# A change to a kernel

A Trainium2 kernel in Tile for eight cores. Each change is traced through the code before it is run; then its result is given, and at the end why.

## The inputs

From the reference program:

~~~python
kernel_name = 'mk_cond_resid_d1_seqx_r2_e96b3f'
_drawn_inputs = setup_float32
def setup_float32(seed: int=0):
    np.random.seed(seed)
    _w = jnp.asarray
    def _rec_inputs():
        import jax
        import jax.numpy as jnp
        _rk = jax.random.key(0)
        x = -0.0003929 + 0.9999 * jax.random.normal(jax.random.fold_in(_rk, 1), (128, 128, 512), jnp.float32)
        _lenS = 128 - jax.random.randint(jax.random.fold_in(_rk, 7), (128,), 0, max(1, 128 // 4) + 1, jnp.int32)
        _lenS2 = 128 - jax.random.randint(jax.random.fold_in(_rk, 8), (128,), 0, max(1, 128 // 4) + 1, jnp.int32)
        cond_2048 = 0.00782532 + 1.00527 * jax.random.normal(jax.random.fold_in(_rk, 11), (128, 1024), jnp.float32)
        return (x, cond_2048)
    x, cond_2048 = _rec_inputs()
    def _L0_cond_setup():
        import jax, jax.numpy as jnp
        import numpy as np
        B, S, D_MODEL, D_INNER, D_STATE = (4, 2048, 512, 1024, 16)
        key = jax.random.key(0)
        ks = jax.random.split(key, 12)
        inp = {'x': jax.random.normal(ks[0], (B, S, D_MODEL), jnp.float32), 't_emb': jax.random.normal(ks[1], (B, D_INNER), jnp.float32), 'W_in': jax.random.normal(ks[2], (2 * D_INNER, D_MODEL), jnp.float32) * 0.02, 'W_conv': jax.random.normal(ks[3], (D_INNER, 1, 4), jnp.float32) * 0.1, 'b_conv': jnp.zeros((D_INNER,), jnp.float32), 'ln_g': jnp.ones((D_INNER,), jnp.float32), 'ln_b': jnp.zeros((D_INNER,), jnp.float32), 'W_xproj': jax.random.normal(ks[4], (3 * D_STATE, D_INNER), jnp.float32) * 0.02, 'W_dt': jax.random.normal(ks[5], (D_STATE, D_STATE), jnp.float32) * 0.01, 'b_dt': jax.random.uniform(ks[6], (D_STATE,), jnp.float32) * 0.1, 'A_log': jax.random.normal(ks[7], (D_STATE,), jnp.float32) * 0.1, 'D': jnp.ones((D_INNER,), jnp.float32) * 0.1, 'W_out': jax.random.normal(ks[8], (D_MODEL, D_INNER), jnp.float32) * 0.02}
        return inp
    _L0_cond_all = _L0_cond_setup()
    _L0_cond_in = {k: v for k, v in _L0_cond_all.items() if k in ('W_in', 'W_conv', 'b_conv', 'ln_g', 'ln_b', 'W_xproj', 'W_dt', 'b_dt', 'A_log', 'D', 'W_out')}
    del _L0_cond_all
    return {'x': x, 'cond_2048': cond_2048, 'L0_cond_W_in': _L0_cond_in['W_in'], 'L0_cond_W_conv': _L0_cond_in['W_conv'], 'L0_cond_b_conv': _L0_cond_in['b_conv'], 'L0_cond_ln_g': _L0_cond_in['ln_g'], 'L0_cond_ln_b': _L0_cond_in['ln_b'], 'L0_cond_W_xproj': _L0_cond_in['W_xproj'], 'L0_cond_W_dt': _L0_cond_in['W_dt'], 'L0_cond_b_dt': _L0_cond_in['b_dt'], 'L0_cond_A_log': _L0_cond_in['A_log'], 'L0_cond_D': _L0_cond_in['D'], 'L0_cond_W_out': _L0_cond_in['W_out']}
def setup_float32(seed=0):
    import zlib
    import numpy as np
    out = dict(_drawn_inputs(seed))
    spreads = {'L0_cond_b_conv': (0.0, 0.1),
     'L0_cond_ln_g': (1.0, 0.2),
     'L0_cond_ln_b': (0.0, 0.1),
     'L0_cond_D': (0.10000000149011612, 0.6)}
    factors = {'L0_cond_W_dt': 34.564, 'L0_cond_b_dt': 27.367, 'L0_cond_A_log': 8.0}
    for name, (base, spread) in spreads.items():
        noise = np.random.default_rng([zlib.crc32(name.encode()), seed]).standard_normal(out[name].shape)
        drawn = base * np.exp(spread * noise) if base else spread * noise
        out[name] = jnp.asarray(drawn.astype(out[name].dtype))
    for name, factor in factors.items():
        out[name] = (out[name] * factor).astype(out[name].dtype)
    return out
def setup_inputs():
    return {k: jnp.asarray(v).astype(jnp.bfloat16) for k, v in setup_float32(0).items()}
~~~

## The kernel

This version passes the check below.

~~~python
from contextlib import ExitStack
import ml_dtypes
import numpy as np
import concourse.bass as bass
from concourse import mybir
from concourse.dve_ops import TENSOR_ADD_SAT
F32 = mybir.dt.float32
F16 = mybir.dt.float16
BF16 = mybir.dt.bfloat16
ACT = mybir.ActivationFunctionType
ALU = mybir.AluOpType
NB = 16
S = 128
DM = 512
DI = 1024
TB = 16
NK = S // TB
PREFIX = "L0_cond_"
def input_shard_spec():
    eight = ("core_a", "core_b", "hbm")
    return {"x": (eight, None, None), "cond_2048": (eight, None)}
def _constants():
    p = np.arange(128)
    j, tq, b = p // 32, (p // 8) % 4, p % 8
    t = tq * 4 + j
    dp = np.zeros((128, 4, 128), np.float16)
    for s in range(4):
        dp[(p + 32 * s) % 128, s, p] = 1
    pi = np.zeros((128, 128), np.float32)
    pi[p, t * 8 + b] = 1
    m48 = np.zeros((128, 48), np.float32)
    m48[:32, :32] = np.eye(32)
    rep = np.zeros((128, 128), np.float32)
    rep[p[:16], :] = (np.arange(128)[None, :] % 16 == np.arange(16)[:, None])
    first = [("idb", np.eye(128)), ("piT", pi.T)]
    half = [
        ("dp", dp.reshape(128, 512)),
        ("mtok", b[:, None] == np.arange(8)),
        ("rt", t[:, None] == np.arange(16)),
        ("mbd", (p // 16)[:, None] == np.arange(8)),
        ("mt4", tq[:, None] == np.arange(4)),
        ("m32", (p % 32)[:, None] == np.arange(32)),
    ]
    brain = [
        ("pi", pi),
        ("m48", m48),
        ("rep", rep),
    ]
    return first, half, brain
def kernel(tc, ins, outs):
    nc = tc.nc
    ctx = ExitStack()
    with ctx:
        _body(ctx, tc, nc, ins, outs)
def _body(ctx, tc, nc, ins, outs):
    x, cond = ins["x"], ins["cond_2048"]
    W = {k[len(PREFIX):]: v for k, v in ins.items() if k.startswith(PREFIX)}
    out = outs[0]
    cst = ctx.enter_context(tc.sbuf_pool(name="cst", bufs=1))
    wrk = ctx.enter_context(tc.sbuf_pool(name="wrk", bufs=2))
    hp = ctx.enter_context(tc.sbuf_pool(name="hp", bufs=16))
    pu = ctx.enter_context(tc.psum_pool(name="pu", bufs=3))
    pb = ctx.enter_context(tc.psum_pool(name="pb", bufs=2))
    C = {}
    parts3 = _constants()
    def load_const(i, nm, dt, npdt, eng):
        arr = np.concatenate([np.asarray(v, np.float32) for _, v in parts3[i]], axis=1).astype(npdt)
        t_ = cst.tile(list(arr.shape), dt, name="k_" + nm)
        eng.dma_start(out=t_[:], in_=nc.inline_tensor(arr, name="c_" + nm)[:])
        o = 0
        for n, v in parts3[i]:
            C[n] = t_[:, o:o + v.shape[1]]
            o += v.shape[1]
    early = [True]
    flip = [0]
    def bank(dtype=F32):
        n = 512 if dtype == F32 else 1024
        if early[0]:
            flip[0] += 1
            if flip[0] % 5 > 1:
                return pu.tile([128, 2 * n], dtype, name="u", tag="u")[:, 0:n]
        return pb.tile([128, n], dtype, name="bank", tag="bank")[:, :]
    WT = []
    def fetch_win(r):
        wt = hp.tile([128, 2, DM], BF16, name="wt", tag="h0", bufs=16)
        nc.sync.dma_start(out=wt[:], in_=W["W_in"][r * 128:(r + 2) * 128, :].rearrange("(a p) d -> p a d", p=128))
        WT.append((r, wt))
    ones = hp.tile([128, 128], F16, name="ones", tag="h1", bufs=16)
    nc.vector.memset(ones[:], 1.0)
    gb = cst.tile([128, DI], BF16, name="gb")
    nc.vector.memset(gb[:], 0.0)
    half = cst.tile([128, 2], F32, name="half")
    nc.vector.memset(half[:], 0.5)
    warm = cst.tile([128, 2], F32, name="warm")
    load_const(0, "ci", BF16, ml_dtypes.bfloat16, nc.sync)
    idb = C["idb"]
    wcr = hp.tile([8, 512], BF16, name="wcr", tag="h1", bufs=16)
    nc.scalar.dma_start(out=wcr[:], in_=W["W_conv"][:, :, :].rearrange("(o p) a q -> o (p a q)", p=128))
    load_const(1, "ch", F16, np.float16, nc.gpsimd)
    dp = C["dp"].rearrange("p (s n) -> p s n", s=4)
    fetch_win(0)
    xs = [wrk.tile([128, 2, DM], BF16, name="x", tag="x", bufs=5)]
    xq = x[:, :, :].rearrange("(g b) t d -> b t g d", g=2)
    for b, eng in enumerate((nc.scalar, nc.gpsimd, nc.sync, nc.scalar, nc.gpsimd, nc.sync, nc.scalar, nc.gpsimd)):
        eng.dma_start(out=xs[0][b::8, :, :], in_=xq[b, 0:TB])
    fetch_win(2)
    cnd = hp.tile([16, DI], BF16, name="cnd", tag="h1", bufs=16)
    nc.gpsimd.dma_start(out=cnd[:], in_=cond[:, :])
    vrow = hp.tile([24, 128], BF16, name="vrow", tag="h1", bufs=16)
    for i, n in enumerate(("ln_g", "ln_b", "b_conv")):
        nc.scalar.dma_start(out=vrow[8 * i:8 * i + 8, :], in_=W[n][:].rearrange("(o p) -> o p", p=128))
    nc.scalar.activation(warm[:], half[:], ACT.Silu)
    fetch_win(4)
    fetch_win(6)
    load_const(2, "cb", BF16, ml_dtypes.bfloat16, nc.sync)
    wx = hp.tile([48, DI], BF16, name="wx", tag="h1", bufs=16)
    nc.sync.dma_start(out=wx[:], in_=W["W_xproj"][:, :])
    nc.sync.dma_start(out=C["m48"][32:48, 32:48], in_=W["W_dt"][:, :].rearrange("a b -> b a"), allow_slow_non_contiguous=True)
    small = cst.tile([16, 2], BF16, name="small")
    nc.sync.dma_start(out=small[:, 0:1], in_=W["b_dt"][:].unsqueeze(1), allow_slow_non_contiguous=True)
    nc.sync.dma_start(out=small[:, 1:2], in_=W["A_log"][:].unsqueeze(1), allow_slow_non_contiguous=True)
    nc.gpsimd.dma_start(out=gb[16:17, :], in_=W["ln_g"][:].unsqueeze(0))
    nc.gpsimd.dma_start(out=gb[17:18, :], in_=W["ln_b"][:].unsqueeze(0))
    winT = cst.tile([128, 4, 2 * DI], BF16, name="winT")
    woutT = cst.tile([128, 8, DM], BF16, name="woutT")
    dbc = cst.tile([128, DI], BF16, name="dbc")
    nc.gpsimd.dma_start(out=dbc[:], in_=W["D"][:].partition_broadcast(128))
    xdr = [nc.dram_tensor(f"xrel{k}", [2, 128, DM], BF16) for k in range(NK)]
    def relay_x(k):
        if k < NK:
            for g in range(2):
                nc.sync.dma_start(out=xdr[k][g].rearrange("(t b) d -> b t d", b=8), in_=x[g * 8:g * 8 + 8, k * TB:(k + 1) * TB, :])
    def load_x(k):
        t_ = wrk.tile([128, 2, DM], BF16, name="x", tag="x", bufs=5)
        nc.sync.dma_start(out=t_[:], in_=xdr[k][:, :, :].rearrange("g p d -> p g d"))
        xs.append(t_)
    relay_x(1)
    wp = cst.tile([128, 8, 49], F16, name="wp")
    nc.vector.memset(wp[:], 1.0)
    zero16 = cst.tile([128, 16], F32, name="zero16")
    nc.vector.memset(zero16[:], 0.0)
    minus1 = cst.tile([128, 2, 16], F32, name="minus1")
    nc.vector.memset(minus1[:], -1.0)
    xr = cst.tile([128, 8, 2, 19, 8], F16, name="xr")
    nc.gpsimd.memset(xr[:, :, :, 0:3, :].rearrange("p c g t b -> p (c g) (t b)"), 0.0)
    NW = 2
    WYs, MSs = [], []
    for i in range(NW):
        ms = cst.tile([128, 2, 128], F16, name=f"ms{i}")
        nc.gpsimd.memset(ms[:], 0.0)
        MSs.append(ms)
        wy = cst.tile([128, 2, 16, 32], F16, name=f"wy{i}")
        nc.gpsimd.memset(wy[:], 0.0)
        WYs.append(wy)
    hzero = hp.tile([128, DI], F16, name="h", tag="h1", bufs=16)
    nc.gpsimd.memset(hzero[:], 0.0)
    cvec = cst.tile([128, 56], F32, name="cvec")
    lng, lnb, bcv = cvec[:, 0:8], cvec[:, 8:16], cvec[:, 16:24]
    teT = cst.tile([128, 8, 2, 8], F32, name="teT")
    diagw = cst.tile([128, 8, 4, 128], F16, name="diagw")
    dg = cst.tile([128, 8, 128], F16, name="dg")
    mt4 = cst.tile([128, 4], F32, name="mt4")
    wraw = cst.tile([128, 8, 48], F16, name="wraw")
    srow = cst.tile([128, 2, 48], F32, name="srow")
    bda = cst.tile([128, 2], F32, name="bda")
    bB = hp.tile([128, 8, 128], F16, name="bB", tag="h1", bufs=16)
    def turn_win():
        r, wt = WT.pop(0)
        pt = bank(BF16)
        for a in range(2):
            for kd in range(4):
                nc.tensor.transpose(pt[:, (kd * 2 + a) * 128:(kd * 2 + a + 1) * 128], wt[:, a, kd * 128:(kd + 1) * 128], idb)
        if early[0] and r % 4:
            nc.vector.tensor_copy(out=winT[:, :, r * 128:(r + 2) * 128], in_=pt.rearrange("p (k c) -> p k c", k=4))
        else:
            nc.scalar.copy(out=winT[:, :, r * 128:(r + 2) * 128], in_=pt.rearrange("p (k c) -> p k c", k=4))
    def warm_up():
        ps = bank()
        for _ in range(9):
            nc.tensor.matmul(ps, lhsT=ones[:], rhs=ones[:].unsqueeze(1).to_broadcast([128, 4, 128]), start=True, stop=True)
    def taps():
        pt = bank(BF16)
        for q in range(4):
            nc.tensor.transpose(pt[:, 8 * q:8 * q + 8], wcr[:].rearrange("o (p q) -> o q p", q=4)[:, q, :], idb[0:8, 0:8])
        nc.vector.tensor_copy(out=cvec[:, 24:56], in_=pt[:, 0:32])
    def diagonals(c):
        for q in range(4):
            nc.vector.tensor_scalar(out=diagw[:, c, q, :], in0=dp[:, 0, :], scalar1=cvec[:, 24 + q * 8 + c:25 + q * 8 + c], scalar2=None, op0=ALU.mult)
    def embedding():
        pt = bank(BF16)
        for c in range(8):
            nc.tensor.transpose(pt[:, 16 * c:16 * c + 16], cnd[:, c * 128:(c + 1) * 128], idb[0:16, 0:16])
        nc.vector.tensor_copy(out=teT[:].rearrange("p c g b -> p (c g b)"), in_=pt[:, 0:128])
    def vectors():
        pt = bank(BF16)
        nc.tensor.transpose(pt[:, 0:24], vrow[:], idb[0:24, 0:24])
        nc.vector.tensor_copy(out=cvec[:, 0:24], in_=pt[:, 0:24])
        nc.vector.tensor_copy(out=mt4[:], in_=C["mt4"])
        nc.gpsimd.tensor_copy(out=bB[:], in_=lnb.unsqueeze(2).to_broadcast([128, 8, 128]))
        for c in range(8):
            nc.gpsimd.tensor_tensor(out=dg[:, c, :], in0=dp[:, 0, :], in1=lng[:, c:c + 1].to_broadcast([128, 128]), op=ALU.mult)
    def project_weights():
        wps = bank()
        for c in range(8):
            nc.tensor.matmul(wps[:, c * 48:(c + 1) * 48], lhsT=wx[:, c * 128:(c + 1) * 128], rhs=C["m48"][0:48, :], start=True, stop=True)
        nc.vector.tensor_copy(out=wraw[:], in_=wps[:, 0:384].rearrange("p (c m) -> p c m", c=8))
        nc.vector.tensor_tensor(out=wp[:, :, 0:48], in0=wraw[:], in1=lng.unsqueeze(2).to_broadcast([128, 8, 48]), op=ALU.mult)
    def more_weights():
        srp = bank()
        for c in range(8):
            nc.tensor.matmul(srp[:, 0:48], lhsT=ones[:], rhs=wp[:, c, 0:48], start=(c == 0), stop=(c == 7))
        for c in range(8):
            nc.tensor.matmul(srp[:, 64:112], lhsT=bB[:, c, :], rhs=wraw[:, c, :], start=(c == 0), stop=(c == 7))
        nc.vector.tensor_copy(out=srow[:], in_=srp[:, 0:128].rearrange("p (a m) -> p a m", a=2)[:, :, 0:48])
        bap = bank()
        nc.tensor.matmul(bap[:, 0:2], lhsT=C["rep"][0:16, :], rhs=small[:], start=True, stop=True)
        nc.vector.tensor_copy(out=bda[:, 0:1], in_=bap[:, 0:1])
        nc.scalar.activation(bda[:, 1:2], bap[:, 1:2], ACT.Tanh)
        nc.vector.tensor_scalar(out=bda[:, 1:2], in0=bda[:, 1:2], scalar1=-0.01, scalar2=None, op0=ALU.mult)
    def piece(pe, act=0.0, pool=0.0, need=None, mark=None):
        return pe, act, pool, need, mark
    def late_weights():
        for r in range(8, 16, 2):
            fetch_win(r)
        wts = []
        for r in range(4):
            wt = hp.tile([128, DI], BF16, name="wt", tag="h0", bufs=16)
            nc.sync.dma_start(out=wt[:], in_=W["W_out"][r * 128:(r + 1) * 128, :])
            wts.append(wt)
        for _ in range(4):
            yield piece(0.55, 0.95)
            turn_win()
        for r in range(4):
            yield piece(0.55, 0.95)
            pt = bank(BF16)
            for c in range(8):
                nc.tensor.transpose(pt[:, c * 128:(c + 1) * 128], wts[r][:, c * 128:(c + 1) * 128], idb)
            nc.scalar.copy(out=woutT[:, :, r * 128:(r + 1) * 128], in_=pt.rearrange("p (c m) -> p c m", c=8))
    ST = {}
    def front(k):
        st = ST[k] = {}
        yield piece(0.55, 0.95, need=("x", k), mark=("xT", k))
        if k == 0:
            warm_up()
            turn_win()
            taps()
        pt = bank(BF16)
        for kd in range(4):
            for g in range(2):
                nc.tensor.transpose(pt[:, (kd * 2 + g) * 128:(kd * 2 + g + 1) * 128], xs[k][:, g, kd * 128:(kd + 1) * 128], C["piT"])
        xT = st["xT"] = wrk.tile([128, 4, 2, 128], BF16, name="xT", tag="xT", bufs=4)
        if k == 0:
            nc.vector.tensor_copy(out=xT[:].rearrange("p a b c -> p (a b c)"), in_=pt)
        else:
            nc.scalar.copy(out=xT[:].rearrange("p a b c -> p (a b c)"), in_=pt)
        if k == 0:
            diagonals(0)
            diagonals(1)
            embedding()
        xc = st["xc"] = wrk.tile([128, 8, 2, 224], F16, name="xc", tag="xc", bufs=2)
        def conv(cp):
            ps = bank()
            for a in range(2):
                c = cp * 2 + a
                for g in range(2):
                    for q in range(4):
                        nc.tensor.matmul(ps[:, a * 256 + g * 128:a * 256 + (g + 1) * 128], lhsT=diagw[:, c, q, :],
                                         rhs=xr[:, c, g, q:q + 16, :].rearrange("p (u j) b -> p j u b", j=4), start=(q == 0), stop=(q == 3))
            for a in range(2):
                c = cp * 2 + a
                nc.scalar.activation(xc[:, c, :, 96:224], ps[:, a * 256:(a + 1) * 256].rearrange("p (g n) -> p g n", g=2), ACT.Silu, bias=bcv[:, c:c + 1])
            if k == 0:
                for a in range(2):
                    c = cp * 2 + a
                    nc.gpsimd.tensor_copy(out=xc[:, c, :, 0:96], in_=xc[:, c, :, 128:224])
            elif cp == 3:
                nc.scalar.dma_start(out=xc[:, :, :, 0:96].rearrange("p c g n -> p (c g) n"), in_=xc[:, :, :, 128:224].rearrange("p c g n -> p (c g) n"))
        for cp in range(4):
            if k == 0:
                if cp < 3:
                    turn_win()
                if cp == 1:
                    vectors()
            yield piece(-0.58, need=("xT", k))
            ps = bank()
            for a in range(2):
                c = cp * 2 + a
                o = ps[:, a * 256:(a + 1) * 256]
                for kd in range(4):
                    for g in range(2):
                        nc.tensor.matmul(o[:, g * 128:(g + 1) * 128], lhsT=winT[:, kd, c * 128:(c + 1) * 128], rhs=xT[:, kd, g, :].rearrange("p (j u b) -> p u j b", u=4, j=4), start=(kd == 0 and g == 0 and a == 0), stop=(kd == 3), skip_group_check=True)
                if a == 0:
                    yield piece(0.58, 0.5, 1.1, mark=("xr", k, cp))
            dst = xr[:, cp * 2:cp * 2 + 2, :, 3:19, :].rearrange("p c g t b -> p (c g) t b")
            src = ps.rearrange("p (e t b) -> p e t b", e=4, t=16)
            emb = teT[:, cp * 2:cp * 2 + 2].rearrange("p c g b -> p (c g) b").unsqueeze(2).to_broadcast([128, 4, 16, 8])
            if early[0]:
                nc.vector.tensor_tensor(out=dst, in0=src, in1=emb, op=ALU.add)
                if k == 0 and cp < 3:
                    diagonals(2 * cp + 2)
                    diagonals(2 * cp + 3)
            else:
                nc.scalar.copy(out=dst, in_=src)
                nc.gpsimd.tensor_tensor(out=dst, in0=dst, in1=emb, op=ALU.add)
            if cp:
                yield piece(1.1, 0.75, need=("xr", k, cp - 1))
                conv(cp - 1)
        yield piece(1.1, 0.75, need=("xr", k, 3), mark=("xc", k))
        if k == 0:
            project_weights()
            more_weights()
        conv(3)
        yield piece(1.4, 0.2, 0.45, need=("xc", k), mark=("pr", k))
        ps = bank()
        psv = ps.rearrange("p (g n) -> p g n", g=2)
        for g in range(2):
            for c in range(8):
                for j in range(4):
                    blk = xc[:, c, g, 96 + 32 * j:128 + 32 * j]
                    nc.tensor.matmul(psv[32 * j:32 * j + 32, g, 0:32], lhsT=blk, rhs=blk, start=(c == 0 and g == 0), stop=(c == 7), skip_group_check=True)
            for c in range(8):
                nc.tensor.matmul(psv[:, g, 32:81], lhsT=xc[:, c, g, 96:224], rhs=wp[:, c, :], start=False, stop=(c == 7), skip_group_check=True)
        pr = st["pr"] = wrk.tile([128, 2, 81], F32, name="pr", tag="pr", bufs=1)
        nc.scalar.copy(out=pr[:], in_=psv[:, :, 0:81])
        if k + 1 < NK:
            nc.gpsimd.tensor_copy(out=xr[:, :, :, 0:3, :].rearrange("p c g t b -> p (c g) (t b)"),
                                  in_=xr[:, :, :, 16:19, :].rearrange("p c g t b -> p (c g) (t b)"))
    def back(k):
        st = ST[k]
        xc, pr = st["xc"], st["pr"]
        yield piece(0, 0, 0.3, need=("pr", k), mark=("a0", k))
        fast = early[0]
        ve = nc.vector if fast else nc.gpsimd
        e2 = wrk.tile([128, 2], F32, name="e2", tag="e2")
        junk = wrk.tile([128, 2, 32], F32, name="jd", tag="jd", bufs=1)
        if fast:
            for g in range(2):
                nc.vector.tensor_tensor_reduce(out=junk[:, g, :], in0=pr[:, g, 0:32], in1=C["m32"], scale=1.0 / DI, scalar=0.0, op0=ALU.mult, op1=ALU.add, accum_out=e2[:, g:g + 1])
        else:
            nc.gpsimd.tensor_tensor(out=junk[:], in0=pr[:, :, 0:32], in1=C["m32"].unsqueeze(1).to_broadcast([128, 2, 32]), op=ALU.mult)
        yield piece(0, 0.45, 2.2, need=("a0", k), mark=("b0", k))
        if not fast:
            for g in range(2):
                nc.scalar.activation(junk[:, g, :], junk[:, g, :], ACT.Copy, scale=1.0 / DI, accum_out=e2[:, g:g + 1])
        sv = wrk.tile([128, 4, 2], F32, name="sv", tag="sv")
        ms = MSs[k % NW]
        ve.tensor_scalar(out=sv[:, 0, :], in0=pr[:, :, 80], scalar1=-1.0 / DI, scalar2=1.0, op0=ALU.mult, op1=ALU.mult)
        ve.tensor_tensor(out=sv[:, 3, :], in0=sv[:, 0, :], in1=sv[:, 0, :], op=ALU.mult)
        ve.tensor_tensor(out=sv[:, 3, :], in0=e2[:], in1=sv[:, 3, :], op=ALU.subtract)
        ve.tensor_scalar(out=sv[:, 3, :], in0=sv[:, 3, :], scalar1=0.0, scalar2=1e-5, op0=ALU.max, op1=ALU.add)
        nc.gpsimd.tensor_tensor(out=sv[:, 1, :], in0=sv[:, 3, :], in1=half[:], op=ALU.pow)
        wide = [128, 2, 48]
        q = wrk.tile(wide, F32, name="q", tag="q")
        q2 = wrk.tile(wide, F32, name="q2", tag="q2")
        ve.tensor_tensor(out=q[:], in0=srow[:, 0, :].unsqueeze(1).to_broadcast(wide), in1=sv[:, 0, :].unsqueeze(2).to_broadcast(wide), op=ALU.mult)
        ve.tensor_tensor(out=q[:], in0=q[:], in1=pr[:, :, 32:80], op=ALU.add)
        yield piece(0, 0, 1.8, need=("b0", k), mark=("b1", k))
        if fast:
            nc.vector.reciprocal(out=sv[:, 2, :], in_=sv[:, 1, :])
        else:
            nc.gpsimd.tensor_tensor(out=sv[:, 2, :], in0=sv[:, 1, :], in1=minus1[:, 0, 0:2], op=ALU.pow)
        ve.tensor_copy(out=ms[:, :, 16:19], in_=sv[:, 0:3, :].rearrange("p a g -> p g a"))
        ve.tensor_tensor(out=q2[:], in0=srow[:, 1, :].unsqueeze(1).to_broadcast(wide), in1=sv[:, 1, :].unsqueeze(2).to_broadcast(wide), op=ALU.mult)
        ve.tensor_tensor(out=q[:], in0=q[:], in1=q2[:], op=ALU.add)
        ve.tensor_tensor(out=q[:], in0=q[:], in1=sv[:, 2, :].unsqueeze(2).to_broadcast(wide), op=ALU.mult)
        yield piece(0.5, 0.6, need=("b1", k), mark=("b2", k))
        pm = bank()
        for gh in range(4):
            nc.tensor.matmul(pm[:, gh * 128:(gh + 1) * 128], lhsT=ms[:, gh // 2, :], rhs=dp[:, (4 - gh) % 4, :], start=True, stop=True)
        msT = wrk.tile([128, 512], F16, name="msT", tag="msT", bufs=1)
        nc.scalar.copy(out=msT[:], in_=pm)
        pr2 = bank()
        for gh in range(4):
            nc.tensor.matmul(pr2[:, gh:gh + 1], lhsT=dp[:, (4 - gh) % 4, :], rhs=ms[:, gh // 2, 18:19], start=True, stop=True)
        rs = wrk.tile([128, 4], F32, name="rs", tag="rs")
        nc.scalar.copy(out=rs[:], in_=pr2[:, 0:4])
        yield piece(1.1, 1.15, need=("b2", k))
        xn = st["xn"] = [wrk.tile([128, 2, 512], F16, name=f"xn{g}", tag=f"xn{g}", bufs=2) for g in range(2)]
        n2 = wrk.tile([128, 4], F32, name="n2", tag="n2")
        for gh in range(4):
            g, h = gh // 2, gh % 2
            ps = bank()
            for c4 in range(4):
                c = h * 4 + c4
                nc.tensor.matmul(ps[:, c4 * 128:(c4 + 1) * 128], lhsT=xc[:, c, g, (3 - gh) * 32:(3 - gh) * 32 + 128], rhs=dg[:, c, :], start=(c4 == 0), stop=False, skip_group_check=True)
            nc.tensor.matmul(ps, lhsT=msT[:, gh * 128:(gh + 1) * 128], rhs=gb[:, h * 512:(h + 1) * 512], start=False, stop=True, skip_group_check=True)
            nc.scalar.activation(xn[g][:, h, :], ps, ACT.Copy, scale=rs[:, gh:gh + 1])
            if gh == 1:
                yield piece(1.1, 2.45, need=("b2", k))
        for gh in range(4):
            g, h = gh // 2, gh % 2
            jk = wrk.tile([128, 512], BF16, name="jk", tag="jk", bufs=1)
            if fast and h:
                nc.vector.tensor_tensor_reduce(out=jk[:], in0=xn[g][:, h, :], in1=xn[g][:, h, :], scale=1.0, scalar=0.0, op0=ALU.mult, op1=ALU.add, accum_out=n2[:, gh:gh + 1])
            else:
                nc.scalar.activation(jk[:], xn[g][:, h, :], ACT.Square, accum_out=n2[:, gh:gh + 1])
            if gh == 1:
                yield piece(0, 1.4, mark=("b5", k))
        n2b = wrk.tile([128, 4], BF16, name="n2b", tag="n2b")
        nc.scalar.copy(out=n2b[:], in_=n2[:])
        yield piece(0.15, 0.1, 0.75, need=("b5", k), mark=("b6", k))
        pn = bank()
        for gh in range(4):
            nc.tensor.matmul(pn[:, gh // 2:gh // 2 + 1], lhsT=dp[:, gh, :], rhs=n2b[:, gh:gh + 1], start=(gh % 2 == 0), stop=(gh % 2 == 1))
        sB = wrk.tile([128, 2], F32, name="sB", tag="sB")
        nc.scalar.copy(out=sB[:], in_=pn[:, 0:2])
        nc.gpsimd.tensor_tensor(out=sB[:], in0=sB[:], in1=half[:], op=ALU.pow)
        yield piece(0, 0, 2.1, need=("b6", k), mark=("b7", k))
        ve.tensor_scalar(out=sB[:], in0=sB[:], scalar1=1.0, scalar2=1.0, op0=ALU.min, op1=ALU.mult)
        ve.tensor_tensor(out=q[:, :, 0:16], in0=q[:, :, 0:16], in1=sB[:].unsqueeze(2).to_broadcast([128, 2, 16]), op=ALU.mult)
        L = wrk.tile([128, 2, 3, 128], F16, name="L", tag="L", bufs=1)
        for g in range(2):
            ve.tensor_tensor(out=L[:, g, :, :].rearrange("p s (b d) -> p s b d", b=8),
                                    in0=q[:, g, :].rearrange("p (s d) -> p s d", s=3).unsqueeze(2).to_broadcast([128, 3, 8, 16]),
                                    in1=C["mtok"].unsqueeze(1).unsqueeze(3).to_broadcast([128, 3, 8, 16]), op=ALU.mult)
        yield piece(0.2, 0.6, need=("b7", k), mark=("b8", k))
        sc = bank()
        scp = sc[:, 0:96].rearrange("p (g s t) -> p g s t", g=2, s=3)
        for g in range(2):
            for s_ in range(3):
                nc.tensor.matmul(scp[:, g, s_, :], lhsT=L[:, g, s_, :], rhs=C["rt"], start=True, stop=True)
        av = wrk.tile([128, 2, 16], F32, name="av", tag="av")
        nc.scalar.activation(av[:], scp[:, :, 2, :], ACT.Tanh, bias=bda[:, 0:1])
        scv = wrk.tile([128, 2, 2, 16], F32, name="scv", tag="scv")
        nc.scalar.copy(out=scv[:], in_=scp[:, :, 0:2, :])
        nc.scalar.activation(av[:], av[:], ACT.Copy, scale=bda[:, 1:2], bias=1.0)
        yield piece(0, 0, 2.6, need=("b8", k), mark=("b9", k))
        P = st["P"] = wrk.tile([128, 2, 16], F32, name="P", tag="P")
        for g in range(2):
            init = 1.0 if k == 0 else ST[k - 1]["P"][:, g, 15:16]
            nc.vector.tensor_tensor_scan(out=P[:, g, :], data0=av[:, g, :], data1=zero16[:], initial=init, op0=ALU.mult, op1=ALU.add)
        rP = wrk.tile([128, 2, 16], F32, name="rP", tag="rP")
        nc.vector.reciprocal(out=rP[:], in_=P[:])
        BT = wrk.tile([128, 2, 16], F32, name="BT", tag="BT")
        ve.tensor_tensor(out=BT[:], in0=scv[:, :, 0, :], in1=rP[:], op=ALU.mult)
        Lt = wrk.tile([128, 2, 224], F16, name="Lt", tag="Lt", bufs=1)
        for g in range(2):
            for lo, n, j0 in ((96, 4, 0), (0, 3, 1)):
                ve.tensor_tensor(out=Lt[:, g, lo:lo + 32 * n].rearrange("p (j u b) -> p j u b", j=n, u=4),
                                        in0=BT[:, g, :].rearrange("p (u j) -> p j u", j=4)[:, j0:j0 + n, :].unsqueeze(3).to_broadcast([128, n, 4, 8]),
                                        in1=C["mbd"].unsqueeze(1).unsqueeze(1).to_broadcast([128, n, 4, 8]), op=ALU.mult)
        yield piece(0.5, 1.9, 1.8, need=("b9", k))
        pw = bank()
        for gh in range(4):
            nc.tensor.matmul(pw[:, gh * 128:(gh + 1) * 128], lhsT=Lt[:, gh // 2, (3 - gh) * 32:(3 - gh) * 32 + 128], rhs=dp[:, 0, :], start=True, stop=True)
        WU = st["WU"] = wrk.tile([128, 4, 4, 128], F16, name="WU", tag="WU")
        for u in range(4):
            nc.scalar.activation(WU[:, :, u, :], pw.rearrange("p (a n) -> p a n", a=4), ACT.Copy, scale=mt4[:, u:u + 1])
        st["wy"] = True
        hl = st["hl"] = wrk.tile([128, 2, 2, 16], F32, name="hl", tag="hl")
        ve.tensor_scalar(out=hl[:, 0], in0=rP[:], scalar1=10.0, scalar2=1.0, op0=ALU.mult, op1=ALU.mult)
        ve.tensor_scalar(out=hl[:, 1], in0=rP[:], scalar1=-10.0, scalar2=1.0, op0=ALU.mult, op1=ALU.mult)
        CP = wrk.tile([128, 2, 16], F32, name="CP", tag="CP")
        nc.gpsimd.tensor_tensor(out=CP[:], in0=scv[:, :, 1, :], in1=P[:], op=ALU.mult)
        WY = st["WY"] = WYs[k % NW]
        for g in range(2):
            for u in range(4):
                nc.gpsimd.tensor_tensor(out=WY[:, g, u * 4:u * 4 + 4, u * 8:u * 8 + 8],
                                        in0=CP[:, g, u * 4:u * 4 + 4].unsqueeze(2).to_broadcast([128, 4, 8]),
                                        in1=C["mbd"].unsqueeze(1).to_broadcast([128, 4, 8]), op=ALU.mult)
    def inject(k, t, g):
        st = ST[k]
        u_ = pu.tile([128, DI], F32, name="u", tag="u")
        for h in range(2):
            gh = g * 2 + h
            r = 32 * ((t + gh) % 4)
            nc.tensor.matmul(u_[:, h * 512:(h + 1) * 512], lhsT=st["WU"][r:r + 32, gh, t // 4, :], rhs=st["xn"][g][r:r + 32, h, :], start=True, stop=True)
        return u_
    def burst(k, t):
        return [inject(k, t, g) for g in range(2)]
    def scan(k, t, g, u_):
        st = ST[k]
        hs = st.setdefault("h", {})
        prev = hzero if (k == 0 and t == 0) else (hs[t - 1, g] if t else ST[k - 1]["h"][TB - 1, g])
        hn = hs[t, g] = hp.tile([128, DI], F16, name=f"h{g}", tag=f"h{g}", bufs=16)
        nc.vector.custom_op(TENSOR_ADD_SAT, out=hn[:], in0=prev[:], in1=u_[:], s0=st["hl"][:, 0, g, t:t + 1], s1=st["hl"][:, 1, g, t:t + 1])
    def scan_step(k, t, us):
        for g in range(2):
            scan(k, t, g, us[g])
    def make_xd(k, g, h):
        xd = ST[k].setdefault("xd", {})
        if h == 0:
            xd[g] = wrk.tile([128, 2, 512], F16, name=f"xd{g}", tag=f"xd{g}", bufs=1)
        nc.gpsimd.tensor_tensor(out=xd[g][:, h, :], in0=ST[k]["xn"][g][:, h, :], in1=dbc[:, h * 512:(h + 1) * 512], op=ALU.mult)
    evs = [nc.dram_tensor(f"ev{i}", [8, 128, 2 * DM], BF16) for i in range(NK - 1)]
    ov = out[:, :, :].rearrange("(r g b) (k t) d -> k r g t b d", r=8, g=2, k=NK)
    ovb = out[:, :, :].rearrange("(r g b) (k t) d -> k g b t r d", r=8, g=2, k=NK)
    def y_rows(ps, k, g, h, us, first, fresh=False):
        st = ST[k]
        if first:
            nc.tensor.matmul(ps, lhsT=dp[:, g * 2 + h, :], rhs=st["xd"][g][:, h, :], start=True, stop=False, skip_group_check=True)
        for u in us:
            for j in range(4):
                t = u * 4 + j
                nc.tensor.matmul(ps[32 * j:32 * j + 32, :], lhsT=st["WY"][:, g, t, :], rhs=st["h"][t, g][:, h * 512:(h + 1) * 512], start=(fresh and u == us[0]), stop=(u == us[-1]), skip_group_check=True)
    def first_y(k):
        st = ST[k]
        st["ya"] = []
        for g in range(2):
            for h in range(2):
                yield piece(1.0, 0.5, need=("xd", k, g))
                ps = bank()
                y_rows(ps, k, g, h, (0, 1), True)
                ya = wrk.tile([128, 512], F16, name="ya", tag="ya", bufs=5)
                nc.scalar.copy(out=ya[:], in_=ps)
                st["ya"].append(ya)
    def second_y(k):
        st = ST[k]
        st["yb"] = []
        for g in range(2):
            for h in range(2):
                yield piece(0.72, 0.5, 1.1, mark=("second", k, g, h))
                ps = bank()
                y_rows(ps, k, g, h, (2, 3), False, True)
                y2 = wrk.tile([128, 512], F16, name="y2", tag="y2", bufs=4)
                nc.scalar.copy(out=y2[:], in_=ps)
                ya = st["ya"][g * 2 + h]
                nc.gpsimd.tensor_tensor(out=ya[:], in0=ya[:], in1=y2[:], op=ALU.add)
    def gates(k, mult):
        st = ST[k]
        st["sg"] = []
        for g in range(2):
            sg = wrk.tile([128, 2, 512], BF16, name="sg", tag="sg")
            st["sg"].append(sg)
            for h in range(2):
                yield piece(1.0, 0.5, 1.1 if mult else 0, need=("xT", k), mark=("yb", k, g))
                ps = bank()
                for kd in range(4):
                    nc.tensor.matmul(ps, lhsT=st["xT"][:, kd, g, :], rhs=winT[:, kd, DI + h * 512:DI + (h + 1) * 512], start=(kd == 0), stop=(kd == 3))
                nc.scalar.activation(sg[:, h, :], ps, ACT.Silu)
                if mult:
                    yb = wrk.tile([128, 512], BF16, name="yb", tag="yb", bufs=5)
                    nc.gpsimd.tensor_tensor(out=yb[:], in0=st["ya"][g * 2 + h][:], in1=sg[:, h, :], op=ALU.mult)
                    st["yb"].append(yb)
    def turn_z(k, g):
        st = ST[k]
        pt = bank(BF16)
        for c in range(8):
            nc.tensor.transpose(pt[:, c * 128:(c + 1) * 128], st["yb"][g * 2 + c // 4][:, (c % 4) * 128:(c % 4 + 1) * 128], C["pi"])
        zT = wrk.tile([128, 8, 128], BF16, name="zT", tag="zT")
        st.setdefault("zT", {})[g] = zT
        return pt, zT[:].rearrange("p a b -> p (a b)")
    def project(k, g, ps, cs, residual):
        if residual:
            nc.tensor.matmul(ps, lhsT=idb, rhs=xs[k][:, g, :], start=True, stop=False)
        for c in cs:
            nc.tensor.matmul(ps, lhsT=ST[k]["zT"][g][:, c, :], rhs=woutT[:, c, :], start=(c == 0 and not residual), stop=(c == 7))
    def phase3(k):
        st = ST[k]
        yield from gates(k, True)
        for g in range(2):
            yield piece(0.55, 0.95, need=("yb", k, g), mark=("zT", k, g))
            pt, zf = turn_z(k, g)
            nc.scalar.copy(out=zf, in_=pt)
        st["ot"] = wrk.tile([128, 2, DM], BF16, name="ot", tag="ot")
        for g in range(2):
            yield piece(-1.08, need=("zT", k, g))
            ps = bank()
            project(k, g, ps, range(4), False)
            yield piece(1.08, 0.5, 1.1, mark=("ot", k))
            project(k, g, ps, range(4, 8), False)
            of = wrk.tile([128, DM], F32, name="of", tag="of", bufs=1)
            nc.scalar.copy(out=of[:], in_=ps)
            nc.gpsimd.tensor_tensor(out=st["ot"][:, g, :], in0=of[:], in1=xs[k][:, g, :], op=ALU.add)
    def gather(k):
        yield piece(0, need=("ot", k))
        ot, ev = ST[k]["ot"], evs[k]
        with tc.collective(replica_groups=[list(range(8))], shared_outs=[ev[:, :, :]], sems=1) as cc:
            (recv,) = cc.sems
            cc.remote_dma_broadcast_einops(ev[:, :, :], ot[:].rearrange("p g d -> p (g d)"), remote_sem=recv, repeat="R p f -> S R p f", strict_dest=False)
            cc.wait_inc(recv, 16, acquire=[ev[:, :, :]])
        for r in range(8):
            for g in range(2):
                nc.sync.dma_start(out=ov[k, r, g], in_=ev[r, :, g * DM:(g + 1) * DM].rearrange("(t b) d -> t b d", b=8))
    every = winT[:].rearrange("p a b -> p (a b)").rearrange("p (g r d) -> p g r d", g=2, r=8)
    def drain(*gens):
        gens = list(gens)
        while gens:
            for g_ in list(gens):
                if next(g_, None) is None:
                    gens.remove(g_)
    def chain(*gens):
        for g_ in gens:
            yield from g_
    class Clock:
        def __init__(self):
            self.pe = self.act = self.pool = 0.0
            self.ends = [0.0, 0.0, 0.0]
            self.banks = [0.0, 0.0]
            self.is_open = False
            self.marks = {}
        def start(self, piece, need=True):
            begin = self.pe
            if need and piece[3]:
                begin = max(begin, self.marks.get(piece[3], 0.0))
            return begin if self.is_open or not piece[0] else max(begin, self.banks[0])
        def run(self, piece):
            pe, act, pool, _, mark = piece
            begin = end = self.start(piece)
            if pe:
                self.pe = end = begin + abs(pe)
                self.is_open = pe < 0
            if act:
                self.act = end = max(self.act, end + 0.15) + act
            if pe > 0:
                self.banks = [self.banks[1], end + 0.15]
            if pool:
                self.pool = end = max(self.pool, end + 0.15) + pool
            if mark:
                self.marks[mark] = end + 0.15
        def inject(self, back, cost):
            self.pe = max(self.pe, self.ends[-back] + 0.1) + cost
            return self.pe
        def scan(self, ready, extra=0.0):
            self.ends = self.ends[1:] + [max(self.ends[-1], ready + 0.15) + 1.26 + extra]
    class Streams:
        def __init__(self, clock):
            self.clock = clock
            self.gens, self.open, self.spent = [], None, 0.0
        def add(self, gen, cost, head=0.0, side=False):
            first = next(gen, None)
            if first:
                self.gens.append([gen, head, (1.0 - head) / cost, side, first])
        def __bool__(self):
            return bool(self.gens)
        def step(self, deadline=None, side=True, only_side=False, only=None):
            gens = [self.open] if self.open else [e for e in self.gens if (e[3] if only_side else side or not e[3])]
            if only in gens:
                gens = [only]
            if not gens:
                return None
            def order(e_):
                wait = self.clock.start(e_[4]) - self.clock.start(e_[4], False) - 0.1
                if e_[4][2] and not e_[3]:
                    wait = max(wait, self.clock.pool - self.clock.pe - 2.0)
                return max(wait, 0.0), not e_[3], e_[1]
            e = min(gens, key=order)
            now = e[4]
            if deadline is not None and self.clock.start(now) + abs(now[0]) > deadline:
                return None
            self.clock.run(now)
            if not e[3]:
                self.spent += abs(now[0])
            e[1] += abs(now[0]) * e[2]
            self.open = e if now[0] < 0 else None
            e[4] = next(e[0], None)
            if e[4] is None:
                self.gens.remove(e)
            return "side" if e[3] and now[0] else True
    E = mybir.EngineType
    with tc.manual_schedule(engines={E.PE, E.DVE, E.Pool, E.Activation}):
        drain(front(0))
        load_x(1)
        relay_x(2)
        chain_ = back(0)
        next(chain_)
        f1 = front(1)
        next(f1)
        fill = {1: 1, 3: 1, 5: 1, 7: 1, 8: 1, 9: 1, 10: 1}
        n = 0
        while True:
            more = next(chain_, None)
            for _ in range(fill.get(n, 0)):
                next_f1 = next(f1, None)
            if more is None:
                break
            n += 1
        early[0] = False
        clock = Clock()
        def resumed(first, gen):
            yield first
            yield from gen
        us = burst(0, 0)
        ready = [clock.inject(1, 0.2), clock.inject(1, 0.2)]
        for k in range(NK - 1):
            streams = Streams(clock)
            if k == 0:
                load_x(2)
                relay_x(3)
                clock.marks["x", 2] = 4.0
            if k == 0:
                streams.add(chain(resumed(next_f1, f1), front(2)), 18.0)
                streams.add(late_weights(), 5.0)
                total = 18.0 + 5.0
            else:
                streams.add(chain(second_y(k - 1), phase3(k - 1), gather(k - 1)), 13.5)
                main = streams.gens[0]
                total = 14.5
                if k + 2 < NK:
                    streams.add(front(k + 2), 12.0)
                    total += 12.0
            total += 4.0
            side = None
            for t in range(TB):
                scan_step(k, t, us)
                for r in ready:
                    clock.scan(r)
                if t == TB // 2 and k + 3 < NK:
                    load_x(k + 3)
                    relay_x(k + 4)
                    clock.marks["x", k + 3] = clock.pe + 4.0
                if t == TB // 2:
                    streams.add(first_y(k), 4.0, 0.4)
                if side is None and ("pr", k + 1) in clock.marks:
                    side = back(k + 1)
                    streams.add(side, 4.0, 0.0, True)
                limit = 2
                while streams.spent < (t + 1) * total / TB + 2.0:
                    did = streams.step(clock.ends[-1] - 0.55, limit > 0)
                    if did is None:
                        break
                    limit -= did == "side"
                if t == 7 and k:
                    while ("second", k - 1, 1, 1) not in clock.marks:
                        assert streams.step(only=main)
                if t in (3, 4, 6, 7):
                    g, h = divmod((3, 4, 6, 7).index(t), 2)
                    make_xd(k, g, h)
                    clock.pool = max(clock.pool, clock.ends[-2]) + 1.1
                    clock.marks["xd", k, g] = clock.pool + 0.15
                if t == TB - 1:
                    while "wy" not in ST[k + 1]:
                        if side is None and ("pr", k + 1) in clock.marks:
                            side = back(k + 1)
                            streams.add(side, 4.0, 0.0, True)
                        did = streams.step(only_side=side is not None)
                        assert did
                us = burst(k + (t + 1) // TB, (t + 1) % TB)
                ready = [clock.inject(3, 0.2), clock.inject(2, 0.2)]
            while streams.step():
                pass
        k = NK - 1
        st = ST[k]
        st["yb"], st["ot"] = {}, wrk.tile([128, 2, DM], BF16, name="ot", tag="ot")
        half_t = TB // 2
        seq = [(t, g) for t in range(half_t) for g in range(2)] + [(t, g) for g in range(2) for t in range(half_t, TB)]
        queue = {seq[0]: us[0], seq[1]: us[1]}
        streams = Streams(clock)
        streams.add(chain(second_y(k - 1), phase3(k - 1), gather(k - 1)), 13.5)
        streams.add(gates(k, False), 4.0, 0.5)
        ys = {}
        cc_stack = ExitStack()
        def multiply(g, h):
            yb = wrk.tile([128, 512], BF16, name="yb", tag="yb", bufs=5)
            nc.vector.tensor_tensor(out=yb[:], in0=ys[g, h], in1=st["sg"][g][:, h, :], op=ALU.mult)
            st["yb"][g * 2 + h] = yb
        def finish_z(g):
            pt, zf = turn_z(k, g)
            nc.scalar.copy(out=zf[:, 0:512], in_=pt[:, 0:512])
            if g:
                nc.vector.tensor_copy(out=zf[:, 512:1024], in_=pt[:, 512:1024])
            else:
                nc.scalar.copy(out=zf[:, 512:1024], in_=pt[:, 512:1024])
        def finish_o(g):
            ps = bank()
            project(k, g, ps, range(8), True)
            nc.scalar.copy(out=st["ot"][:, g, :], in_=ps)
            cc.remote_dma_broadcast_einops(every[:, g], st["ot"][:, g, :], remote_sem=cc.sems[g], repeat="R p f -> S p R f")
        def store(g):
            cc.wait_inc(cc.sems[g], 16, acquire=[every[:, g]])
            for b in range(8):
                (nc.scalar if g and b % 2 else nc.sync).dma_start(out=ovb[k, g, b], in_=every[b::8, g])
        for i, (t, g) in enumerate(seq):
            scan(k, t, g, queue.pop((t, g)))
            clock.scan(ready.pop(0))
            if i + 2 < len(seq):
                queue[seq[i + 2]] = inject(k, *seq[i + 2])
                ready.append(clock.inject(2, 0.3))
            while streams.spent < (i + 1) * 17.5 / 20 + 1.0 and streams.step(clock.ends[-1] + 2.0 - 0.1):
                pass
            if i in (6, 9, 12, 15):
                j = (6, 9, 12, 15).index(i)
                make_xd(k, j // 2, j % 2)
            if i == 22:
                while streams.step():
                    pass
                cc = cc_stack.enter_context(tc.collective(replica_groups=[list(range(8))], shared_outs=[every], sems=2))
            if i in (23, 24):
                h = i - 23
                ys[0, h] = bank()
                y_rows(ys[0, h], k, 0, h, range(4), True)
            if i in (24, 25):
                multiply(0, i - 24)
            if i == 26:
                finish_z(0)
            if i == 28:
                finish_o(0)
            if i == 29:
                acc = pu.tile([128, DI], F32, name="u", tag="u")
                for h in range(2):
                    ys[1, h] = acc[:, h * 512:(h + 1) * 512]
                    y_rows(ys[1, h], k, 1, h, range(3), True)
        for h in range(2):
            y_rows(ys[1, h], k, 1, h, (3,), False)
        for h in range(2):
            multiply(1, h)
        finish_z(1)
        finish_o(1)
        store(0)
        store(1)
        cc_stack.close()
~~~

## The check

Each version is built for the chip and then run in the instruction-level simulator with its race detector on. The run must end, and the outputs must be finite and agree with the reference within bounds. A version can fail by a data race, a semaphore race, a deadlock, NaN or inf, wrong values, a read of memory that it has not written, or a refusal by the build. The simulator fills memory that was never written with NaN and refuses most reads of bytes that still belong to an earlier tile. Tile gives a tile its slot at its first write; tiles of one tag take their slots in the order in which the code first writes them, while other ready work may be reordered; a deadlock over slots is found when the kernel is built.

## Change 1, to the kernel above

~~~diff
--- before.py
+++ after.py
@@ -710,8 +710,9 @@
                     if did is None:
                         break
                     limit -= did == "side"
-                if t == 7 and k:
-                    while ("second", k - 1, 1, 1) not in clock.marks:
+                if t in (2, 3, 5, 6) and k:
+                    g, h = divmod((2, 3, 5, 6).index(t), 2)
+                    while ("second", k - 1, g, h) not in clock.marks:
                         assert streams.step(only=main)
                 if t in (3, 4, 6, 7):
                     g, h = divmod((3, 4, 6, 7).index(t), 2)
~~~

### Trace

1. The diff has one hunk, inside the `for t in range(TB)` loop for k = 0..6. The single forced run of `second_y(k - 1)` at `t == 7` becomes four runs at t = 2, 3, 5, 6. These wait in the Python scheduler for the marks (0,0), (0,1), (1,0), (1,1). No tile, tag, shape, semaphore or instruction is added. What may move is the emission order of pieces using tags `bank`, `y2`, `ya`, the `h0`/`h1` reads and the Pool queue.

2. Does the forcing end? `divmod` of 0..3 by 2 gives the four pairs in the order in which `second_y` yields them. `step` calls `self.clock.run(now)`, which records the mark, and then `next(e[0], None)`, which emits that piece's body. The body is therefore emitted before the `while` tests again. `main = streams.gens[0]` is set for every k >= 1. If main has already passed the piece, the mark exists and the loop is skipped.

3. Can `assert streams.step(only=main)` fail? No deadline is passed, so only an empty `gens` returns None. If another generator is open, for example front after `piece(-0.58)`, `gens` is `[self.open]` and main is not in it. The open piece then closes first and returns True. Main runs on the next trip. No bank is left half used.

4. h slots: tags `h0` and `h1` have 16 slots and each block writes 16 tiles per tag. The tile of (k, 8) therefore takes the slot of (k-1, 8), read by `y_rows(ps, k, g, h, (2, 3), False, True)`. It is enough that all such reads are emitted before `scan_step(k, 8, us)`. Before the change the last was forced after scan 7; now it is forced after scan 6. Slots 0..7 of k-1 were read by `first_y(k-1)`, drained by `while streams.step(): pass` in the previous iteration. The limit is met one step sooner.

5. Are the inputs of the earlier pieces written at t = 2? h of (k-1, 8..15) was scanned in iteration k-1, `st["ya"]` was filled by the drained `first_y`, and WY of k-1 was built by `back` before block k-1 began. All precede, under the same names.

6. `WYs[k % NW]` with NW = 2: `back(k+1)` overwrites the buffer that `second_y(k-1)` reads. Does the write now precede a read? The write lies in back's last piece, behind the chain b0..b9. Forcing the reads by t = 6 instead of 7 cannot place them later against a given write, although clock changes may shift back. Back takes at most two side pieces per t outside the t = 15 loop and has thirteen or more yields, so by t = 5 at most twelve have run. The last read at t = 6 can still meet the thirteenth or fourteenth. Counting the yields: a0, b0, b1, b2, two xn, the square, b5, b6, b7, b8, b9 and the last make thirteen, needing at least seven t trips. Every piece after b2 also waits on marks through the clock, several microseconds of Pool each, against 1.26 per scan and two scans per t. The older limit at t = 7 was looser, so this closes.

7. `pr` has one slot: `front(k+2)` writes it after `back(k+1)` has read it by piece b0. Forced main pieces raise `spent`, which delays front. Back sorts ahead of main at equal wait. The order does not tighten.

8. `ya` has five slots. `first_y(k)` starts at t = 8, and its second tile needs the first gate multiply of k-1. Could first_y overtake gates because of the Pool term `self.clock.pool - self.clock.pe - 2.0`? Main is now at least as free to reach gates before t = 8, and its Pool adds are spread out instead of lumped at t = 7. The exact clock values cannot be formed by hand; the tendency is favourable.

9. `y2` has four slots and `bank` two, each released in emission order by ACT or Pool. The forced pieces sit between a scan and the next burst on PE, and depend only on emitted work. Xd: `make_xd(k, ...)` follows on Pool, and `first_y(k-1)` has already read the old tile. The reassigned `g, h` are not read by any closure.

10. For k = 7 the loop is unchanged; only the starting clock differs, and gates(7) holds four pieces, so main still proceeds before i = 16. The riskiest access is the h slot reuse at t = 8, closed by the forcing at t = 6. The forecast is a pass, with the clock-dependent `ya` order as the remaining risk.

Verdict before the run: it passes the check (chance of passing: 84 in 100).

### Result

The version deadlocked.

~~~text
concourse.bass_interp.DeadlockException: Deadlock detected!
Tile x_2768 (needed by I-2769, InstDMACopy from kernel.py::135) is waiting for a slot of tag 'x' (without tag= or offset=, a tile's tag is its name) of pool 'wrk' (bufs=5); all of that tag's slots are held by x_124, x_1258, x_2019, x_588, x_808.
Tile ya_2180 (needed by I-2181, InstTensorCopy from kernel.py::505) is waiting for a slot of tag 'ya' (without tag= or offset=, a tile's tag is its name) of pool 'wrk' (bufs=5); all of that tag's slots are held by ya_1437, ya_1524, ya_2033, ya_2114, ya_2168.
Tile bank_2200 (needed by I-2201, InstMatmult from kernel.py::529) is waiting for a slot of tag 'bank' (without tag= or offset=, a tile's tag is its name) of pool 'pb' (bufs=2); all of that tag's slots are held by bank_2170, bank_2192.
If the tiles on a line above must be live at the same time, raise bufs= for their tag or give some of them another tag.
Core 0, ins I-2197, InstActivation from kernel.py::530 deadlocked waiting for instruction I-2181, InstTensorCopy from kernel.py::505 to start in instruction I-2197
Core 0, ins I-2199, InstTensorTensor from kernel.py::533 deadlocked waiting for instruction I-2197, InstActivation from kernel.py::530 to complete in instruction I-2199
Core 0, ins I-2202, InstMatmult from kernel.py::529 deadlocked waiting for instruction I-2201, InstMatmult from kernel.py::529 to start in instruction I-2202
Core 0, ins I-2203, InstMatmult from kernel.py::529 deadlocked waiting for instruction I-2202, InstMatmult from kernel.py::529 to start in instruction I-2203
Core 0, ins I-2205, InstActivation from kernel.py::530 deadlocked waiting for instruction I-2204, InstMatmult from kernel.py::529 to complete in instruction I-2205
Core 0, ins I-2205, InstActivation from kernel.py::530 deadlocked waiting for instruction I-2197, InstActivation from kernel.py::530 to start in instruction I-2205
[cut]
~~~

## Trying a fix

`ya_2180` is the fourth `ya` of `first_y(1)`; `x_2019` (`load_x(4)`) and `x_2768` (`load_x(5)`) fix the block. Three new tiles and two of block 0, `ya_1437` and `ya_1524`, hold the five slots. The third new-block tile beyond the spare slot needs the third gate multiply, I-2199. That waits for Silu I-2197, which stands behind copy I-2181 on Activation: a cycle. Step 8 put the question and leaned the wrong way. The four forced steps shift the clock; `order` defers gate pieces for Pool backlog, while `first_y` declares no Pool work. `need` only ranks. A repair must emit three gate pieces before `first_y`; more slots would strain SBUF. The last block's `gates(k, False)` can likewise overtake `gates(6)` and hold both `sg` slots, so it is chained.

~~~diff
--- before.py
+++ after.py
@@ -701,4 +701,6 @@
                     clock.marks["x", k + 3] = clock.pe + 4.0
                 if t == TB // 2:
+                    while k and ("yb", k - 1, 1) not in clock.marks:
+                        assert streams.step(only=main)
                     streams.add(first_y(k), 4.0, 0.4)
                 if side is None and ("pr", k + 1) in clock.marks:
@@ -738,6 +740,5 @@
         queue = {seq[0]: us[0], seq[1]: us[1]}
         streams = Streams(clock)
-        streams.add(chain(second_y(k - 1), phase3(k - 1), gather(k - 1)), 13.5)
-        streams.add(gates(k, False), 4.0, 0.5)
+        streams.add(chain(second_y(k - 1), phase3(k - 1), gather(k - 1), gates(k, False)), 17.5)
         ys = {}
         cc_stack = ExitStack()
~~~

The mark `("yb", k - 1, 1)` is recorded at the third gate piece, whose body is emitted before the loop tests again. Three old `ya` tiles are then consumed, and with the spare slot all four new ones fit; the fourth old one is consumed before the next block. No tile grows. The new risk is that shifted clocks reorder `front` and `back` around `pr`, or the unforced `second_y(6)` in the last block; chaining removes its rival there. Chance of passing: 85 in 100.

The patched version passed the check.

The run confirms that the deadlock is gone; the patched version was not run on a chip. The patch cures the fault, with more order than needed: "must emit three gate pieces before `first_y`" is too strong, since only its fourth copy needs all three. "`need` only ranks" is false: it also sets modelled start and the deadline test. No run tested the `sg` chaining alone.

## Why change 1 failed

Under `tc.manual_schedule` the emitted order on Activation holds, so the Silu that feeds the gate multiply releasing a `ya` slot has to be emitted before the copy that waits for that slot. By progress alone gate three (about 0.36) would precede `first_y`'s 0.4, so a modelled wait must have decided; its value is not printed. In the original kernel only the clock's order protected `ya`.

On a chip. The build stops while the instructions are being ordered, so no program exists and nothing reaches a chip.

The trace in hindsight. Step 8 reached the place and the slot rule, then closed it with "the tendency is favourable". It assumed that earlier `second_y` leaves the gates freer. The forcing tests only `"second"` marks, so no line of the failing version requires any gate before `first_y` joins at t = 8. Carrying the slot count on would have shown the missing requirement. Whether the moved forcing reverses the order needs the clock emulated; the risk was visible.

Step 6 miscounts. `back` has twelve yields, since the square piece is the one marked b5. "At most two side pieces per t" is also false: `step` returns "side" only `if e[3] and now[0]`, so zero-PE pieces do not reduce `limit`. Six pieces count, giving three trips, not seven; its WY argument therefore does not close. Nor does every piece after b2 wait on a mark behind microseconds of Pool: the piece marked b5 has neither a `need` nor any Pool cost.

Step 9's freedom of `bank` held only while the draining ACT copies could start. Step 10 called the h slot reuse the riskiest access, but that one was closed by code and the `ya` order was not.

To carry over. When a change moves forced work in a cost-ordered emitter, check for every shared tag that what a slot's release needs on a manually ordered queue is emitted ahead of the next writer on that queue. Where only modelled time gives that order, either work out the clock in full or force the order in code. Here that means counting how many gate multiplies each `ya` tile of `first_y` needs.
